# A change to a kernel

A Trainium2 kernel in raw Bass. Each change is traced through the code before it is run; then its result is given, and at the end why.

## The inputs

From the reference program:

~~~python
kernel_name = 'mk_adaln_ffn_d2_seqx_r4_0ea196'
~~~

The reference program's inputs, by name, type and shape:

~~~text
x: float32 [8, 512, 256]
itok_B_0_8: int32 [8]
itok_B_0_7: int32 [8]
L0_cond_W1: float32 [10, 256, 64]
L0_cond_b1: float32 [10, 64]
L0_cond_W2: float32 [10, 64, 256]
L0_cond_b2: float32 [10, 256]
L0_cond_gamma: float32 [10, 256]
L0_cond_beta: float32 [10, 256]
L0_ffn_W1: float32 [1024, 256]
L0_ffn_b1: float32 [1024]
L0_ffn_W2: float32 [256, 1024]
L0_ffn_b2: float32 [256]
L1_cond_weight: float32 [8, 256, 256]
L1_cond_bias: float32 [8, 256]
L1_ffn_w1: float32 [1024, 256]
L1_ffn_conv_w: float32 [1024, 1, 3]
L1_ffn_conv_b: float32 [1024]
L1_ffn_w2: float32 [256, 1024]
~~~

## The kernel

This version passes the check below. Parts that the changes do not touch are left out, as marked.

~~~python
from contextlib import ExitStack
import numpy as np
import concourse.bass as bass
from concourse import mybir
ALU = mybir.AluOpType
ACT = mybir.ActivationFunctionType
AX_X = mybir.AxisListType.X
F32 = mybir.dt.float32
F16 = mybir.dt.float16
BF16 = mybir.dt.bfloat16
I32 = mybir.dt.int32
U16 = mybir.dt.uint16
P = 128
OFFSET = 1536.0
ROUND = float(3 << 22) + 0x6600
QMAX = 127.0
INTEGER = float(3 << 22)
CODE = 128.0
UNIT = 2.0 ** -24
QEPS = 1e-5
LN_EPS = 1e-5
def build_program(nc, t):
    B, S, D = t["x"].shape
    H = t["w1a"].shape[1]
# ... lines 25 to 27 left out
    KD = D // P
    KH = H // P
    TB = S // P
    HS = S // 2
    HH = H // 2
    PAIRS = B * TB // 2
    NW = float(H * D)
    assert TB == 4 and KD == 2 and KH == 8 and S == 512 and A == 64 and B % 2 == 0
    with ExitStack() as ctx:
        def sb(name, shape, dt=F32):
            return ctx.enter_context(nc.sbuf_tensor(name, shape, dt))
        def sem(name):
            return ctx.enter_context(nc.semaphore(name))
        def sems(name, n):
            return [sem(f"{name}{k}") for k in range(n)]
        def wait(eng, s, n):
            if isinstance(n, int) and n <= 0:
                return
            eng.wait_ge(s, n)
        psum = ctx.enter_context(nc.psum_tensor("banks", [P, 8, 512], F32))
        def bank(k, n=1):
            return psum[:, k, :] if n == 1 else psum[:, k:k + n, :]
        def bank16(k, dt):
            return psum[:, k, :].bitcast(dt)
        id32 = sb("id32", [P, P])
# ... lines 53 to 56 left out
        uncode = sb("uncode", [P, P], BF16)
# ... lines 58 to 65 left out
        ws = sb("ws", [P, 4])
# ... lines 67 to 75 left out
        w_up1 = tern[2][:, :].rearrange("p (k h) -> p k h", k=KD)
# ... lines 77 to 87 left out
        dqb = [sb(f"dqb{k}", [P, S]) for k in range(2)]
# ... lines 89 to 138 left out
        s_raw = sems("s_raw", 4)
# ... lines 140 to 143 left out
        s_tern = sems("s_tern", 4)
# ... lines 145 to 150 left out
        s_ldT = sems("s_ldT", 2)
        s_ldcb = sems("s_ldcb", 2)
        s_ldw2 = sems("s_ldw2", 2)
        s_ldx0 = sems("s_ldx0", 2)
        s_ldx = sems("s_ldx", 2)
# ... lines 156 to 166 left out
        s_nmean = sems("s_nmean", PAIR)
        s_ssq = sem("s_ssq")
        s_vare = sem("s_vare")
        s_rstd = sem("s_rstd")
        s_zg = sem("s_zg")
# ... lines 172 to 177 left out
        s_split = sems("s_split", 3)
        s_qc = sem("s_qc")
        s_zT = sem("s_zT")
        s_qT = sem("s_qT")
# ... lines 182 to 188 left out
        s_r1 = sems("s_r1", TB)
        s_q1T = sems("s_q1T", TB)
        s_dn = sem("s_dn")
        s_down = sem("s_down")
        s_x1 = sems("s_x1", PAIR)
# ... lines 194 to 204 left out
        SP2 = S + 2
        amy = sb("amy", [P, TB])
        sy = sb("sy", [P, TB])
# ... lines 208 to 216 stand in the diff
        conv = [raw_all[:, 2 * k:2 * k + 2, :].rearrange("p a (f s) -> p (a f) s", s=S) for k in range(2)]
        r2 = r1
        q2T = [q1T[k][:, :, :].bitcast(U16) for k in range(TB)]
        am2 = [sb(f"am2_{k}", [P, 1]) for k in range(TB)]
# ... lines 221 to 238 left out
        def bank_x(b):
            return 0
# ... lines 241 to 244 left out
        BANK_U = [3, 4, 7]
        KT = KH // 2
        p_ldw = sems("p_ldw", 2)
# ... lines 248 to 252 left out
        p_xT = sems("p_xT", 2)
        p_xTe = sems("p_xTe", 2)
        p_lin = sems("p_lin", 2)
        p_amy = sem("p_amy")
        p_sy = sem("p_sy")
        p_qsy = sem("p_qsy")
# ... lines 259 to 267 stand in the diff
        p_a = sem("p_a")
        p_last = sem("p_last")
        p_mid = sem("p_mid")
        p_first = sem("p_first")
        p_sum = sem("p_sum")
        p_cT = sems("p_cT", TB)
        p_silu = sems("p_silu", TB)
        p_am2 = sem("p_am2")
        p_s2 = sem("p_s2")
        p_qs2 = sems("p_qs2", TB)
        p_r2 = sems("p_r2", TB)
        p_wide = sems("p_wide", 2)
        p_wideT = sems("p_wideT", 2)
        p_wideTe = sems("p_wideTe", 2)
        p_part = sems("p_part", PAIR)
        p_q2T = sems("p_q2T", TB)
        p_dn = sems("p_dn", TB)
        p_o = sems("p_o", PAIR)
        p_st = sems("p_st", 2)
        def item(ap, n):
            return ap[bass.ds(n, 1)].squeeze(0)
        def on(op, b, *k):
            if 0 <= b < B:
                op(b, *k)
# ... lines 292 to 316 left out
        def _(sp):
            sp.dma_start(ids_sb[:, 0:B], t["ids0"]).then_inc(s_ids, 16)
            def load_adapter(b):
# ... lines 320 to 330 left out
                sp.dma_start(cw2[par][A:A + 1, :], t["cb2"][bass.ds(lang, 1), :]).then_inc(s_ldw2[par], 16)
            def load_langs():
                sp.dma_start(langs[:, :], t["ids0"].to_broadcast([L, B])).then_inc(s_langs, 16)
# ... lines 334 to 340 left out
            def transpose1(b, j):
                sp.wait_ge(s_r1[j], b + 1)
                wait(sp, s_dn, tile(b - 1, j))
                sp.dma_start_transpose(q1T[j][:, :, :].bitcast(U16), r1[j][:, :]).then_inc(s_q1T[j], 16)
            def load2(b):
                par = b % 2
                if b == 0:
                    sp.wait_ge(s_ids, 32)
                subj = sp.value_load(ids_sb[0:1, bass.ds(b + B, 1)], min_val=0, max_val=NS - 1)
                wait(sp, p_lin[1], b - 1)
                sp.dma_start(wl1[par][:, :, :], item(wl_all, subj)).then_inc(p_ldw[par], 16)
            def transpose2(b, k):
                sp.wait_ge(p_r2[k], b + 1)
                if b == 0:
                    sp.wait_ge(s_dn, tile(B - 1, k))
                wait(sp, p_dn[k], b)
                sp.dma_start_transpose(q2T[k][:, :, :], r2[k][:, :]).then_inc(p_q2T[k], 16)
# ... lines 358 to 376 stand in the diff
            def store_last(b, k):
                sp.wait_ge(p_part[k // 2], 2 * b + k % 2 + 1)
                sp.dma_start(x_out[b][:, k, :], tokens(b)[:, k, :]).then_inc(p_st[k // 2], 16)
            def slot2(s):
                once(s, B - 4, transpose2, 3, 2)
# ... lines 382 to 390 stand in the diff
                once(s, B - 4, transpose2, 4, 2)
                once(s, B - 2, transpose2, 6, 2)
                once(s, B - 4, transpose2, 4, 3)
# ... lines 394 to 406 left out
            def first():
                load_first_rows(); load_langs(); load_affine(); load_adapter(0); load_weights(0); load_adapter(1)
                load_ids(); load_weights(1); load_adapter(2); load_adapter(3); load_weights(2); load_weights(3)
                load_table(); load_taps(); transpose1(0, 0); transpose1(0, 1); load_adapter(4); load2(0)
                transpose1(0, 2); transpose1(0, 3); load_adapter(5); transpose1(1, 0); load_adapter(6)
                transpose1(1, 1); transpose1(1, 2); transpose1(1, 3); load2(1); transpose1(2, 0); transpose1(2, 1)
# ... lines 413 to 424 stand in the diff
                store_last(7, 1); store_last(7, 2); store_last(7, 3)
            run(first, slot2, ending)
            sp.wait_ge(p_st[0], 16 * (B + 1))
            sp.wait_ge(p_st[1], 16 * (B + 1))
        @block.scalar
        def _(act):
            def load_first_tokens(p):
                act.dma_start(tokens(0)[:, 2 * p:2 * p + 2, :], x_tiles[0][:, 2 * p:2 * p + 2, :]).then_inc(s_ldx0[p], 16)
            def load_identity():
                act.dma_start(id32[:, :], t["ident"]).then_inc(s_ldid, 16)
# ... lines 435 to 440 left out
            def load_bias2():
                act.dma_start(b2f[:, :], t["b2a"].to_broadcast([P, D])).then_inc(s_ldb2, 16)
            act.wait_ge(s_ones, 1)
            act.activation(tiny[:, :], ones[:, 0:1], ACT.Gelu)
            def scaled_weights(n):
                act.wait_ge(s_wsc, 2 * n + 2)
                act.activation(raw[n], raw[n], ACT.Copy, scale=iws[:, n:n + 1], bias=INTEGER).then_inc(s_wround, 1)
            def ternary(n):
                act.wait_ge(s_wclip, n)
                act.activation(tern[n][:, :], raw[n], ACT.Copy, bias=-INTEGER).then_inc(s_tern[n], 1)
            def identities():
                act.wait_ge(s_ldid, 16)
                act.activation(id16[:, :], id32[:, :], ACT.Copy)
                act.activation(idb[:, :], id32[:, :], ACT.Copy).then_inc(s_ident, 1)
# ... lines 455 to 458 left out
            def bias_leading():
                act.wait_ge(s_wsc, 2)
                act.wait_ge(s_ldb1, 48)
                act.activation(bias9b[:, :], b1row[:, :], ACT.Copy, scale=iws[:, 0:1]).then_inc(s_b1, 1)
            def bias_scaled():
                act.wait_ge(s_b1, 1)
                act.activation(b1row[:, :], b1row[:, :], ACT.Copy, scale=iws[:, 0:1]).then_inc(s_b1, 1)
            def bias_middle():
                act.wait_ge(s_b1, 3)
                act.activation(bias9b[64:P, :], b1rest[64:P, :], ACT.Copy).then_inc(s_b1, 1)
# ... lines 469 to 476 left out
            def adapter_hidden(b):
# ... lines 478 to 480 left out
                for h in range(2):
                    rows = slice(h * A, (h + 1) * A)
                    ins = act.activation(hT[0:A, h * HS:(h + 1) * HS], bank(bank_hidden(b))[rows, 0:HS], ACT.Relu,
                                         bias=cb1[b % 2][rows, 0:1])
                ins.then_inc(s_relu, 1)
            def affine_columns():
                act.wait_ge(s_gbc, 1)
                act.activation(affineT[:, :, :], columns, ACT.Copy).then_inc(s_gbT, 1)
            def squares(b, p):
# ... lines 490 to 494 left out
                ins.then_inc(s_ssq, 1)
# ... lines 496 to 501 left out
            def untranspose_z(b, p):
# ... lines 503 to 506 left out
                act.activation(qcT[p][:, :, :].rearrange("p a c -> p (a c)"),
                               bank16(BANK_QT, BF16)[:, 512:768], ACT.Copy).then_inc(s_qT, 1)
            def gelu(b, j):
                p = j // 2
                act.wait_ge(s_up, tile(b, j))
                act.wait_ge(s_dqz, pair(b, p))
                wait(act, *before(s_r1, b, j, 2))
                act.activation(g1[j % 2][:, :], bank(BANK_UP + 2 * (j % 2), 2), ACT.Gelu,
                               scale=dqz[p][:, j % 2:j % 2 + 1]).then_inc(s_gelu, 1)
            def round1(b, j):
                act.wait_ge(s_qs1, tile(b, j))
                wait(act, s_q1T[j], 16 * b)
                act.activation(r1[j][:, :], g1[j % 2][:, :], ACT.Copy, scale=qs1[j % 2][:, 0:1],
                               bias=CODE).then_inc(s_r1[j], 1)
            def dequant_down1(b, k):
                act.wait_ge(s_dn, tile(b, 2 + k))
                act.wait_ge(s_dq1, pair(b, 1))
                wait(act, s_x1[1], b)
                act.activation(down[:, k, :], bank(BANK_DN)[:, k * D:(k + 1) * D], ACT.Copy,
                               scale=dq1[1][:, k:k + 1]).then_inc(s_down, 1)
            def lead(b, k):
                act.wait_ge(p_xT[k], b + 1)
                wait(act, p_lin[k], b)
                act.activation(x2T[:, 2 * k:2 * k + 2, :, :].rearrange("p a k c -> p (a k c)"),
                               bank(bank_x(b)), ACT.Copy).then_inc(p_xTe[k], 1)
            def round_y(b, k):
                wait(act, p_yT, 16 * b)
                act.wait_ge(p_qsy, b + 1)
                for a in range(2):
# ... lines 536 to 546 stand in the diff
                if g == 0:
                    act.wait_ge(s_const, 32)
                    act.wait_ge(p_pad, 1)
                act.activation(bank(BANK_U[g % 3]), apad[:, f, 2:S + 2], ACT.Copy,
                               scale=taps[:, f, 2:3]).then_inc(p_last, 1)
            def silu(b, k):
                act.wait_ge(p_cT[k], b + 1)
                if wide_bits(b, k):
                    act.wait_ge(p_cT[TB - 1], b)
                else:
                    if b == 0 and k < 2:
                        act.wait_ge(s_r1[k + 2], B)
                    wait(act, p_r2[(k + 2) % TB], b + 1 if k >= 2 else b)
                act.activation(silu_out(b, k), bank(bank_c(b, k), 2), ACT.Silu).then_inc(p_silu[k], 1)
            def round2(b, k):
                act.wait_ge(p_qs2[k], b + 1)
                if b == 0:
                    act.wait_ge(s_q1T[k], 16 * B)
                wait(act, p_q2T[k], 16 * b)
                act.activation(r2[k][:, :], silu_out(b, k), ACT.Copy, scale=qs2[k][:, 0:1],
                               bias=CODE).then_inc(p_r2[k], 1)
            def round_wide(k):
                act.wait_ge(p_qs2[k], B)
                act.activation(wide[k][:, 0:HH], silu_out(B - 1, k)[:, 0:HH], ACT.Copy, scale=qs2[k][:, 0:1],
                               bias=ROUND).then_inc(p_wide[0], 1)
            def untranspose_wide(k):
                act.wait_ge(p_wideT[0], k - 1)
                wait(act, p_dn[k], B - 1)
                act.activation(wideT[k][:, 0:KT, :].rearrange("p f c -> p (f c)"),
                               bank16(BANK_W[k, 0], F16)[:, 0:KT * P], ACT.Copy, bias=-OFFSET).then_inc(p_wideTe[0], 1)
            def dequant2(b, k):
                act.wait_ge(p_dn[k], b + 1)
                act.wait_ge(p_dq2, pair(b, k // 2))
                wait(act, p_o[k // 2], b)
                act.activation(down2_out[:, k, :], bank(BANK_D2)[:, (k % 2) * D:(k % 2 + 1) * D], ACT.Copy,
                               scale=dq2[k // 2][:, k % 2:k % 2 + 1]).then_inc(p_part[k // 2], 1)
            def slot2(s):
                on(silu, s - 2, 0)
                on(round2, s - 3, 3)
                on(last_tap, s - 1, 3)
                on(last_tap, s - 1, 4)
                on(silu, s - 2, 1)
# ... lines 589 to 600 stand in the diff
                on(round2, s - 2, 1)
                on(last_tap, s, 0)
                on(silu, s - 2, 3)
                on(last_tap, s, 1)
                on(last_tap, s, 2)
                on(dequant2, s - 2, 0)
                on(lead, s + 1, 1)
            def first():
# ... lines 609 to 622 left out
                squares(5, 1); round_z(4, 1); ternary(3); gelu(3, 2); untranspose_z(4, 0); dequant_down1(2, 0)
                load_tokens(7); gelu(3, 3); squares(6, 0); dequant_down1(2, 1); untranspose_z(4, 1); adapter_hidden(7)
                round_z(5, 0); gelu(4, 0); squares(6, 1); gelu(4, 1); gelu(4, 2); round_z(5, 1); untranspose_z(5, 0)
                dequant_down1(3, 0); squares(7, 0); gelu(4, 3); dequant_down1(3, 1); untranspose_z(5, 1); gelu(5, 0)
                lead(0, 0); gelu(5, 1); round_z(6, 0); lead(0, 1); squares(7, 1); untranspose_z(6, 0); gelu(5, 2)
# ... lines 628 to 640 stand in the diff
                round_wide(2); dequant2(6, 3); untranspose_wide(2); round_wide(3); untranspose_wide(3)
            run(first, slot2, ending)
        @block.gpsimd
        def _(pool):
# ... lines 645 to 648 left out
            pool.memset(uncode[:, :], -CODE * UNIT).then_inc(s_uncode, 1)
# ... lines 650 to 658 left out
            def bias_table():
                pool.wait_ge(s_ldid, 16)
                pool.tensor_tensor(subjects[:, :], id32[:, 32:32 + NS], id32[:, 64:64 + NS], ALU.add).then_inc(s_subj, 1)
                pool.wait_ge(s_subj, 1)
                pool.tensor_tensor(subjects[:, :], subjects[:, :], id32[:, 96:96 + NS], ALU.add).then_inc(s_subj, 1)
# ... lines 664 to 672 left out
            def negative_mean(b, p):
                pool.wait_ge(s_xx, pair(b, p))
                wait(pool, s_ssq, pair(b - 1, p))
                wait(pool, s_zg, pair(b - 1, p))
                pool.tensor_scalar(nmean[p][:, :], sums[p][:, :], -1.0 / D, 0.0, ALU.mult, ALU.add) \
                    .then_inc(s_nmean[p], 1)
            def inverse_deviation(b, p):
                pool.wait_ge(s_ssq, pair(b, p))
# ... lines 681 to 685 left out
            def residual(b, p):
# ... lines 687 to 690 left out
                pool.tensor_tensor(xs[:, n, :, :], xs[:, n, :, :],
                                   b2f[:, :].unsqueeze(1).to_broadcast([P, 2, D]), ALU.add).then_inc(s_xb, 1)
            def split_scales(b, p):
# ... lines 694 to 696 left out
                pool.tensor_copy(parts[0], qsz[p][:, :].unsqueeze(2).to_broadcast([P, 2, 3])).then_inc(s_split[0], 1)
# ... lines 698 to 700 left out
                pool.tensor_copy(parts[1], qsr1[:, :].unsqueeze(2).to_broadcast([P, 2, 3])).then_inc(s_split[2], 1)
                pool.wait_ge(s_split[2], pair(b, p))
                pool.tensor_tensor(parts[2], qsr1[:, :].unsqueeze(2).to_broadcast([P, 2, 3]),
                                   qc[:, :, 1:2, 1].to_broadcast([P, 2, 3]), ALU.subtract).then_inc(s_qc, 1)
            def scale_of_up1(b, p):
# ... lines 706 to 709 left out
                pool.tensor_scalar(dqz[p][:, :], sz[p][:, :], ws[:, 0:1], 0.0, ALU.mult, ALU.add).then_inc(s_dqz, 1)
# ... lines 711 to 725 left out
            def add_down1(b):
# ... lines 727 to 729 left out
                pool.tensor_tensor(xs[:, n, :, :], xs[:, n, :, :], down[:, :, :], ALU.add).then_inc(s_x1[1], 1)
            def column_sums(n):
                w = w_dn0 if n == 1 else w_dn1
                pool.wait_ge(s_tern[n], 1)
                wait(pool, s_colsum, n // 2)
                pool.tensor_tensor(colpart[:, :, :], w[:, 0:4, :], w[:, 4:8, :], ALU.add).then_inc(s_colpart, 1)
                pool.wait_ge(s_colpart, n)
                pool.tensor_tensor(colpart[:, 0:2, :], colpart[:, 0:2, :], colpart[:, 2:4, :], ALU.add) \
                    .then_inc(s_colpart, 1)
# ... lines 739 to 747 stand in the diff
                pool.tensor_scalar(dq2[p][:, :], s2[p][:, :], ws[:, 3:4], 1.0 if wide_bits(b, 2 * p) else 1.0 / UNIT,
                                   ALU.mult, ALU.mult) \
                    .then_inc(p_dq2, 1)
            def middle_tap(b, f):
                pool.wait_ge(p_a, KH * b + f + 1)
                if b == 0:
                    pool.wait_ge(s_const, 32)
                    pool.wait_ge(s_tern[3], 1)
                    pool.wait_ge(s_wsum, 4)
                if f < TURNED:
                    wait(pool, p_sum, TB * b + f // 2 - 1)
                    out = mid[f // 2 % 2][:, f % 2, :]
                else:
                    wait(pool, p_cT[TB - 1], b - 1)
                    out = mid_last[b % 2][:, :]
                pool.tensor_scalar(out, apad[:, f, 1:S + 1], taps[:, f, 1:2],
                                   convb[:, f:f + 1], ALU.mult, ALU.add).then_inc(p_mid, 1)
            def tap_sum(b, q):
                c = conv[b % 2]
                n = min(2, TURNED - 2 * q)
                pool.wait_ge(p_first, KH * b + 2 * q + n)
                pool.wait_ge(p_mid, KH * b + 2 * q + n)
                pool.tensor_tensor(c[:, 2 * q:2 * q + n, :], c[:, 2 * q:2 * q + n, :],
                                   mid[q % 2][:, 0:n, :], ALU.add).then_inc(p_sum, 1)
            def round2(b, k):
                pool.wait_ge(p_qs2[k], b + 1)
                if b == 0:
                    pool.wait_ge(s_q1T[k], 16 * B)
                wait(pool, p_q2T[k], 16 * b)
                pool.tensor_scalar(r2[k][:, :], silu_out(b, k), qs2[k][:, 0:1], CODE, ALU.mult, ALU.add) \
                    .then_inc(p_r2[k], 1)
# ... lines 779 to 848 left out
        def _(dve):
# ... lines 850 to 854 left out
            def weight_scale(n):
# ... lines 856 to 861 left out
                dve.reciprocal(iws[:, n:n + 1], ws[:, n:n + 1]).then_inc(s_wsc, 1)
            def ternary(n):
# ... lines 864 to 867 left out
                dve.scalar_tensor_tensor(out=tern[n][:, :], in0=raw[n], scalar=thr[:, n:n + 1],
                                         in1=lowb, op0=ALU.is_gt, op1=ALU.subtract).then_inc(s_tern[n], 1)
# ... lines 870 to 872 left out
            def add_adapted(b, p):
# ... lines 874 to 878 left out
                wait(dve, s_zg, pair(b - 1, p))
                wait(dve, s_ssq, pair(b - 1, p))
# ... lines 881 to 886 left out
            def centre(b, p):
# ... lines 888 to 893 left out
                ins.then_inc(s_zg, 1)
            def normalise(b, p):
                dve.wait_ge(s_zg, pair(b, p))
# ... lines 897 to 917 left out
            def absmax1(b, j):
                dve.wait_ge(s_gelu, tile(b, j))
                dve.tensor_reduce(am1[j % 2][:, :], g1[j % 2][:, :], AX_X, ALU.max, apply_absolute_value=True) \
                    .then_inc(s_am1, 1)
            def scale1(b, j):
                dve.wait_ge(s_am1, tile(b, j))
                wait(dve, s_dq1, pair(b - 1, j // 2))
                dve.tensor_scalar(s1[j // 2][:, j % 2:j % 2 + 1], am1[j % 2][:, :], QEPS, 1.0 / QMAX, ALU.max, ALU.mult) \
                    .then_inc(s_s1, 1)
            def inverse1(b, j):
                dve.wait_ge(s_s1, tile(b, j))
                wait(dve, *before(s_r1, b, j, 2))
                dve.reciprocal(qs1[j % 2][:, :], s1[j // 2][:, j % 2:j % 2 + 1]).then_inc(s_qs1, 1)
            def final1(b, k):
                dve.wait_ge(s_dn, tile(b, k))
                dve.wait_ge(s_xb, pair(b, 0))
                dve.wait_ge(s_dq1, pair(b, 0))
                dve.scalar_tensor_tensor(out=xs[:, PAIR * b, k, :], in0=bank(BANK_DN)[:, k * D:(k + 1) * D],
                                         scalar=dq1[0][:, k:k + 1], in1=xs[:, PAIR * b, k, :],
                                         op0=ALU.mult, op1=ALU.add).then_inc(s_x1[0], 1)
            def pads():
                dve.wait_ge(s_const, 32)
                dve.memset(apad[:, :, 0:1], 0.0)
                dve.memset(apad[:, :, S + 1:S + 2], 0.0).then_inc(p_pad, 1)
# ... lines 942 to 945 left out
            def scale_y(b):
                wait(dve, p_dqy, b)
# ... lines 948 to 951 left out
            def inverse_y(b):
                dve.wait_ge(p_sy, b + 1)
                wait(dve, p_ry[0], b)
                wait(dve, p_ry[1], b)
# ... lines 956 to 965 stand in the diff
                wait(dve, p_cT[TB - 1], b - 1)
                dve.scalar_tensor_tensor(out=conv[b % 2][:, f, :], in0=apad[:, f, 0:S],
                                         scalar=taps[:, f, 0:1], in1=bank(BANK_U[(KH * b + f) % 3]),
                                         op0=ALU.mult, op1=ALU.add).then_inc(p_first, 1)
# ... lines 970 to 978 left out
            def inverse2(b, k):
                dve.wait_ge(p_s2, TB * b + k + 1)
                wait(dve, p_r2[k], b)
                dve.reciprocal(qs2[k][:, :], s2[k // 2][:, k % 2:k % 2 + 1]).then_inc(p_qs2[k], 1)
            def final2(b, k):
                dve.wait_ge(p_dn[k], b + 1)
                dve.wait_ge(p_dq2, pair(b, k // 2))
                dve.scalar_tensor_tensor(out=tokens(b)[:, k, :], in0=bank(BANK_D2)[:, (k % 2) * D:(k % 2 + 1) * D],
                                         scalar=dq2[k // 2][:, k % 2:k % 2 + 1], in1=tokens(b)[:, k, :],
                                         op0=ALU.mult, op1=ALU.add).then_inc(p_part[k // 2], 1)
            def untranspose_wide(k):
                dve.wait_ge(p_wideT[1], k - 1)
                wait(dve, p_dn[k], B - 1)
                dve.tensor_scalar(wideT[k][:, KT:KH, :].rearrange("p f c -> p (f c)"),
                                  bank16(BANK_W[k, 1], F16)[:, 0:KT * P], OFFSET, None, ALU.subtract).then_inc(p_wideTe[1], 1)
# ... lines 994 to 1026 left out
            def first():
# ... lines 1028 to 1053 left out
                normalise(6, 1); absmax_z(6, 1); absmax1(5, 0); inverse_z(6, 0); final1(4, 0); scale1(5, 0)
                absmax1(5, 1); inverse1(5, 0); centre(7, 0); scale_z(6, 1); scale1(5, 1); inverse_z(6, 1)
                final1(4, 1); normalise(7, 0); inverse1(5, 1); absmax1(5, 2); absmax_z(7, 0); scale1(5, 2)
                scale_z(7, 0); inverse1(5, 2); inverse_z(7, 0); centre(7, 1); normalise(7, 1); absmax_z(7, 1)
                absmax1(5, 3); scale1(5, 3); inverse1(5, 3); scale_z(7, 1); absmax1(6, 0); scale1(6, 0)
# ... lines 1059 to 1065 stand in the diff
                first_tap(0, 5); inverse1(7, 2); absmax_y(2, 0); scale1(7, 3); first_tap(0, 6); first_tap(0, 7)
                absmax_y(2, 1); dequant(1, 0); dequant(1, 1); dequant(1, 2); inverse1(7, 3); scale_y(2)
                first_tap(1, 0); inverse_y(2); first_tap(1, 1); dequant(1, 3); first_tap(1, 2); absmax2(0, 0)
                scale2(0, 0); final1(7, 0); first_tap(1, 3); dequant(1, 4); dequant(1, 5); inverse2(0, 0)
                dequant(1, 6); first_tap(1, 4); absmax2(0, 1); final1(7, 1); scale2(0, 1); absmax2(0, 2)
# ... lines 1071 to 1081 left out
        def _(pe):
# ... lines 1083 to 1138 left out
            def transpose_z(b, p):
                if b == 0:
                    pe.wait_ge(s_ident, 2)
                pe.wait_ge(s_rz, pair(b, p))
                pe.wait_ge(s_qc, pair(b, p))
                wait(pe, s_qT, pair(b, p - 1))
                r16 = rz[:, :, :].bitcast(F16)
                for k in range(2):
                    for c in range(KD):
                        pe.transpose(bank16(BANK_QT, F16)[:, (k * KD + c) * P:(k * KD + c + 1) * P],
                                     r16[:, k, 2 * c * P:2 * (c + 1) * P:2], id16[:, :])
                for k in range(2):
                    ins = pe.transpose(bank16(BANK_QT, BF16)[:, 512 + k * P:512 + (k + 1) * P],
                                       qc[:, k, :, :].rearrange("p i j -> p (i j)"), idb[:, :])
                ins.then_inc(s_zT, 1)
            def up1(b, j):
                p, k = j // 2, j % 2
                if b == 0:
                    pe.wait_ge(s_tern[0], 1)
                    pe.wait_ge(s_b1, 5)
                    if j > 0:
                        pe.wait_ge(s_wsc, 4)
                    if j < 2:
                        pe.wait_ge(s_xx, pair(j, 1))
                pe.wait_ge(s_qT, pair(b, p))
                wait(pe, s_gelu, tile(b, j - 2))
                for m in range(2):
                    o = bank(BANK_UP + 2 * k + m)
                    for c in range(KD):
                        pe.matmul(o, qT[p][:, k, c, :], w_up0[:, c, m * 512:(m + 1) * 512], start=(c == 0), stop=False)
                    ins = pe.matmul(o, qcT[p][:, k, :], bias9b[:, m * 512:(m + 1) * 512], start=False, stop=True)
                ins.then_inc(s_up, 1)
            def down1(b, j):
                k = j % 2
                if b == 0:
                    pe.wait_ge(s_tern[1], 1)
                    pe.wait_ge(s_uncode, 1)
                    pe.wait_ge(s_colsum, 1)
                pe.wait_ge(s_q1T[j], 16 * (b + 1))
                if j == 0:
                    wait(pe, s_down, 2 * b)
                elif j <= 2:
                    pe.wait_ge(s_x1[0], 2 * b + j)
                else:
                    pe.wait_ge(s_down, 2 * b + 1)
                o = bank(BANK_DN)[:, k * D:(k + 1) * D]
                for c in range(KH):
                    pe.matmul(o, q1T[j][:, c, :].bitcast(F16), w_dn0[:, c, :], start=(c == 0), stop=False)
                ins = pe.matmul(o, uncode[:, :], colsum[1][:, :], start=False, stop=True)
                ins.then_inc(s_dn, 1)
            def transpose_x(b, k):
                pe.wait_ge(s_x1[k], 2 * b + 2 if k == 0 else b + 1)
                if k == 0:
# ... lines 1192 to 1198 stand in the diff
                    for j in range(KD):
                        c = (a * KD + j) * P
                        ins = pe.transpose(bank(bank_x(b))[:, c:c + P], tokens(b)[:, 2 * k + a, j * P:(j + 1) * P],
                                           id32[:, :])
                ins.then_inc(p_xT[k], 1)
            def linear(b, k):
                par = b % 2
                pe.wait_ge(p_xTe[k], b + 1)
                pe.wait_ge(p_ldw[par], 16 * (b // 2 + 1))
                if k == 0:
                    if b == 0:
# ... lines 1210 to 1215 stand in the diff
                    pe.wait_ge(s_ids, 32)
                    pe.wait_ge(s_subj, 2)
                    pe.wait_ge(s_table, 4)
                subj = pe.value_load(ids_sb[0:1, bass.ds(b + B, 1)], min_val=0, max_val=NS - 1)
                for a in range(2):
                    for j in range(KD):
                        pe.matmul(bank(bank_y(b, k))[:, a * D:(a + 1) * D], x2T[:, 2 * k + a, j, :],
                                        wl1[par][:, j, :], start=(j == 0), stop=False)
                    ins = pe.matmul(bank(bank_y(b, k))[:, a * D:(a + 1) * D],
# ... lines 1225 to 1240 stand in the diff
                    pe.wait_ge(p_sum, TB * (b + 1))
                    pe.wait_ge(p_first, KH * (b + 1))
                    pe.wait_ge(p_mid, KH * (b + 1))
                    if b == 0:
                        pe.wait_ge(s_gelu, tile(B - 1, TB - 1))
                if b < B - 1:
                    if k == 0:
                        wait(pe, p_silu[TB - 1], b)
                    else:
                        pe.wait_ge(p_silu[k - 1], b + 1)
                elif k == 0:
                    pe.wait_ge(p_silu[TB - 1], b)
                elif k == 1:
                    pe.wait_ge(p_first, KH * B)
# ... lines 1255 to 1266 left out
            def down2(b, k):
# ... lines 1268 to 1282 left out
                else:
                    pe.wait_ge(p_q2T[k], 16 * (b + 1))
                    for f in range(KH):
                        pe.matmul(o, q2T[k][:, f, :].bitcast(F16), w_dn1[:, f, :], start=(f == 0), stop=False)
                    ins = pe.matmul(o, uncode[:, :], colsum[3][:, :], start=False, stop=True)
                ins.then_inc(p_dn[k], 1)
# ... lines 1289 to 1295 stand in the diff
                    pe.wait_ge(p_ry[0], B)
                else:
                    pe.wait_ge(p_silu[2], B)
                bits = wide[k][:, :].bitcast(F16)
# ... lines 1300 to 1304 left out
            def keep_busy2(i):
                for _ in range(2):
                    pe.matmul(bank(2)[:, 0:P], ones[:, :], ones[:, :], start=True, stop=True)
# ... lines 1308 to 1314 stand in the diff
                on(transpose_x, s + 1, 1)
                on(up, s, 2)
                on(down2, s - 2, 0)
                on(linear, s + 1, 0)
                on(transpose_conv, s - 1, 0)
                on(up, s, 3)
                on(up, s, 4)
                on(linear, s + 1, 1)
                on(transpose_conv, s - 1, 1)
                on(up, s, 5)
# ... lines 1325 to 1331 stand in the diff
                adapter_out(1, 1); weight_total(1); keep_busy(4); keep_busy(5); transpose_z(0, 0); adapter_in(2)
                keep_busy(6); affine_rows(1); adapter_out(2, 0); up1(0, 0); up1(0, 1); keep_busy(7); transpose_z(0, 1)
                adapter_out(2, 1); keep_busy(8); up1(0, 2); up1(0, 3); affine_rows(2); weight_total(2); keep_busy(9)
                keep_busy(10); adapter_in(3); keep_busy(11); transpose_z(1, 0); adapter_out(3, 0); down1(0, 0)
                up1(1, 0); transpose_z(1, 1); adapter_out(3, 1); up1(1, 1); weight_total(3); down1(0, 1)
# ... lines 1337 to 1339 left out
                down1(1, 3); adapter_out(5, 1); transpose_z(3, 1); up1(3, 0); up1(3, 1); affine_rows(5); adapter_in(6)
                down1(2, 0); adapter_out(6, 0); transpose_z(4, 0); down1(2, 1); up1(3, 2); adapter_out(6, 1)
                up1(3, 3); down1(2, 2); up1(4, 0); down1(2, 3); transpose_z(4, 1); adapter_in(7); down1(3, 0)
                affine_rows(6); adapter_out(7, 0); up1(4, 1); down1(3, 1); up1(4, 2); transpose_z(5, 0); up1(4, 3)
                down1(3, 2); adapter_out(7, 1); down1(3, 3); up1(5, 0); transpose_z(5, 1); transpose_x(0, 0)
# ... lines 1345 to 1359 stand in the diff
                keep_busy2(5); transpose_wide(3, 0); down2(7, 2); transpose_wide(3, 1); down2(7, 3)
            run(first, slot2, ending)
def kernel(x, itok_B_0_8, itok_B_0_7, L0_cond_W1, L0_cond_b1, L0_cond_W2, L0_cond_b2, L0_cond_gamma,
# ... lines 1363 to 1369 left out
    B, S, D = x.shape
# ... lines 1371 to 1401 left out
~~~

## The check

Each version is built for the chip and then run in the instruction-level simulator with its race detector on. The run must end, and the outputs must be finite and agree with the reference within bounds. A version can fail by a data race, a semaphore race, a deadlock, NaN or inf, wrong values, a read of memory that it has not written, or a refusal by the build. The simulator fills memory that was never written with NaN and refuses most reads of bytes that still belong to an earlier tile.

## Change 1, to the kernel above

~~~diff
--- before.py
+++ after.py
@@ -208,9 +208,8 @@
         qsy = sb("qsy", [P, TB])
         dqy = sb("dqy", [P, TB])
         ry = sb("ry", [P, TB, D], U16)
-        ryT = sb("ryT", [P, TB, KD, P], U16)
-        yT = [sb(f"yT{k}", [P, TB, KD, P], BF16) for k in range(2)]
-        dqy_rows = nc.dram_tensor("dqy_rows", [B, S], F32, kind="Internal").ap()
+        ryT = [sb(f"ryT{k}", [P, TB, KD, P], U16) for k in range(2)]
+        low_up = sb("low_up", [P, KH])
         mid_last = [sb(f"mid_last{k}", [P, S]) for k in range(2)]
         TURNED = KH - 1
         apad = sb("apad", [P, KH, SP2])
@@ -259,9 +258,10 @@
         p_dqy = sem("p_dqy")
         p_ry = sems("p_ry", 2)
         p_yT = sem("p_yT")
-        p_yTe = sem("p_yTe")
-        p_row = sem("p_row")
-        p_dqb = sems("p_dqb", 2)
+        p_bc = sem("p_bc")
+        p_bce = sem("p_bce")
+        p_low = sem("p_low")
+        p_lowe = sem("p_lowe")
         p_pad = sem("p_pad")
         s_uncode = sem("s_uncode")
         p_up = sem("p_up")
@@ -358,19 +358,9 @@
             def transpose_y(b):
                 sp.wait_ge(p_ry[0], b + 1)
                 sp.wait_ge(p_ry[1], b + 1)
-                wait(sp, p_yTe, b)
-                sp.dma_start_transpose(ryT[:, :, :, :].rearrange("p k j c -> p (k j) c"),
+                wait(sp, p_up, KH * (b - 1))
+                sp.dma_start_transpose(ryT[b % 2][:, :, :, :].rearrange("p k j c -> p (k j) c"),
                                        ry[:, :, :].rearrange("p k d -> p (k d)")).then_inc(p_yT, 16)
-            def store_scales(b):
-                sp.wait_ge(p_dqy, b + 1)
-                sp.dma_start(dqy_rows[b].rearrange("(k p) -> p k", p=P), dqy[:, :], allow_slow_non_contiguous=True).then_inc(p_row, 16)
-            def load_scales(b):
-                sp.wait_ge(p_row, 16 * (b + 1))
-                if b == 0:
-                    sp.wait_ge(s_zg, PAIRS)
-                    sp.wait_ge(s_ssq, PAIRS)
-                wait(sp, p_a, KH * (b - 1))
-                sp.dma_start(dqb[b % 2][:, :], dqy_rows[bass.ds(b, 1), :].to_broadcast([P, S])).then_inc(p_dqb[b % 2], 16)
             def store2(b, p):
                 sp.wait_ge(p_o[p], b + 1)
                 sp.dma_start(x_out[b][:, 2 * p:2 * p + 2, :], tokens(b)[:, 2 * p:2 * p + 2, :]).then_inc(p_st[p], 16)
@@ -382,9 +372,7 @@
                 once(s, B - 4, transpose2, 3, 3)
                 on(store2, s - 5, 1)
                 on(store2, s - 4, 0)
-                on(store_scales, s + 2)
                 on(transpose_y, s + 2)
-                on(load_scales, s + 2)
                 on(transpose2, s, 0)
                 on(transpose2, s, 1)
                 once(s, B - 3, transpose2, 5, 2)
@@ -413,12 +401,12 @@
                 load_adapter(7); transpose1(2, 2); transpose1(2, 3); transpose1(3, 0); transpose1(3, 1)
                 transpose1(3, 2); transpose1(3, 3); transpose1(4, 0); transpose1(4, 1); transpose1(4, 2)
                 transpose1(4, 3); transpose1(5, 0); transpose1(5, 1); transpose1(5, 2); transpose1(5, 3); load2(2)
-                store_scales(0); transpose1(6, 0); transpose1(6, 1); transpose_y(0); load_scales(0); transpose1(6, 2)
-                transpose1(6, 3); transpose1(7, 0); load2(3); store_scales(1); transpose_y(1); load_scales(1)
-                transpose1(7, 1); transpose1(7, 2); load2(4); store_scales(2); transpose_y(2); transpose1(7, 3)
-                load_scales(2); transpose2(0, 0); load2(5); transpose2(0, 1); transpose2(0, 2); store_scales(3)
-                transpose2(0, 3); transpose_y(3); load_scales(3); transpose2(1, 0); transpose2(1, 1); transpose2(1, 2)
-                transpose2(1, 3); store_scales(4); transpose_y(4); load2(6); load_scales(4); transpose2(2, 0)
+                transpose1(6, 0); transpose1(6, 1); transpose_y(0); transpose1(6, 2)
+                transpose1(6, 3); transpose1(7, 0); load2(3); transpose_y(1)
+                transpose1(7, 1); transpose1(7, 2); load2(4); transpose_y(2); transpose1(7, 3)
+                transpose2(0, 0); load2(5); transpose2(0, 1); transpose2(0, 2)
+                transpose2(0, 3); transpose_y(3); transpose2(1, 0); transpose2(1, 1); transpose2(1, 2)
+                transpose2(1, 3); transpose_y(4); load2(6); transpose2(2, 0)
                 transpose2(2, 1); transpose2(2, 2); transpose2(2, 3); load2(7)
             def ending():
                 store2(4, 1); store2(5, 0); store2(5, 1); store2(6, 0); store_last(7, 0); store2(6, 1)
@@ -536,11 +524,13 @@
                     ins = act.activation(ry[:, 2 * k + a, :], bank(bank_y(b, k))[:, a * D:(a + 1) * D], ACT.Copy,
                                          scale=qsy[:, 2 * k + a:2 * k + a + 1], bias=CODE)
                 ins.then_inc(p_ry[k], 1)
-            def lead_q(b):
-                act.wait_ge(p_yT, 16 * (b + 1))
-                wait(act, p_up, KH * (b - 1))
-                act.activation(yT[b % 2][:, :, :, :].rearrange("p k j c -> p (k j c)"),
-                               ryT[:, :, :, :].rearrange("p k j c -> p (k j c)"), ACT.Copy, bias=-CODE).then_inc(p_yTe, 1)
+            def lead_scales(b):
+                act.wait_ge(p_bc, b + 1)
+                if b == 0:
+                    act.wait_ge(s_zg, PAIRS)
+                    act.wait_ge(s_ssq, PAIRS)
+                wait(act, p_a, KH * (b - 1))
+                act.activation(dqb[b % 2][:, :], bank(bank_x(b)), ACT.Copy).then_inc(p_bce, 1)
             def last_tap(b, f):
                 g = KH * b + f
                 act.wait_ge(p_a, g + 1)
@@ -589,12 +579,12 @@
                 on(round_y, s, 0)
                 on(round_y, s, 1)
                 on(dequant2, s - 3, 1)
+                on(lead_scales, s)
                 on(last_tap, s - 1, 5)
                 on(round2, s - 2, 0)
                 on(last_tap, s - 1, 6)
                 on(dequant2, s - 3, 2)
                 on(silu, s - 2, 2)
-                on(lead_q, s)
                 on(last_tap, s - 1, 7)
                 on(lead, s + 1, 0)
                 on(dequant2, s - 3, 3)
@@ -628,13 +618,13 @@
                 round_z(6, 1); dequant_down1(4, 0); gelu(5, 3); untranspose_z(6, 1); dequant_down1(4, 1); gelu(6, 0)
                 round_z(7, 0); gelu(6, 1); round_y(0, 0); round_y(0, 1); gelu(6, 2); untranspose_z(7, 0)
                 round_z(7, 1); dequant_down1(5, 0); gelu(6, 3); gelu(7, 0); dequant_down1(5, 1); untranspose_z(7, 1)
-                lead_q(0); gelu(7, 1); lead(1, 0); gelu(7, 2); last_tap(0, 0); last_tap(0, 1); lead(1, 1)
-                last_tap(0, 2); last_tap(0, 3); round_y(1, 0); last_tap(0, 4); round_y(1, 1); last_tap(0, 5)
-                lead(2, 0); gelu(7, 3); dequant_down1(6, 0); last_tap(0, 6); lead(2, 1); lead_q(1)
+                lead_scales(0); gelu(7, 1); lead(1, 0); gelu(7, 2); last_tap(0, 0); last_tap(0, 1); lead(1, 1)
+                last_tap(0, 2); last_tap(0, 3); round_y(1, 0); last_tap(0, 4); round_y(1, 1); lead_scales(1); last_tap(0, 5)
+                lead(2, 0); gelu(7, 3); dequant_down1(6, 0); last_tap(0, 6); lead(2, 1)
                 dequant_down1(6, 1); last_tap(0, 7); last_tap(1, 0); last_tap(1, 1); last_tap(1, 2); silu(0, 0)
-                round_y(2, 0); round_y(2, 1); last_tap(1, 3); lead(3, 0); silu(0, 1); last_tap(1, 4); round2(0, 0)
+                round_y(2, 0); round_y(2, 1); lead_scales(2); last_tap(1, 3); lead(3, 0); silu(0, 1); last_tap(1, 4); round2(0, 0)
                 silu(0, 2); last_tap(1, 5); last_tap(1, 6); lead(3, 1); round2(0, 1); dequant_down1(7, 0); silu(0, 3)
-                last_tap(1, 7); lead_q(2); dequant_down1(7, 1); last_tap(2, 0); dequant2(0, 0); last_tap(2, 1)
+                last_tap(1, 7); dequant_down1(7, 1); last_tap(2, 0); dequant2(0, 0); last_tap(2, 1)
                 last_tap(2, 2)
             def ending():
                 round2(6, 3); silu(7, 0); silu(7, 1); dequant2(6, 1); silu(7, 2); silu(7, 3); dequant2(6, 2)
@@ -739,9 +729,9 @@
                 pool.wait_ge(s_colpart, n + 1)
                 pool.tensor_tensor(colsum[n][:, :], colpart[:, 0, :], colpart[:, 1, :], ALU.add).then_inc(s_colsum, 1)
             def spread_of_up(b):
-                wait(pool, p_row, 16 * b)
+                wait(pool, p_bc, b)
                 pool.wait_ge(p_sy, b + 1)
-                pool.tensor_scalar(dqy[:, :], sy[:, :], ws[:, 2:3], 0.0, ALU.mult, ALU.add).then_inc(p_dqy, 1)
+                pool.tensor_scalar(dqy[:, :], sy[:, :], ws[:, 2:3], 1.0 / UNIT, ALU.mult, ALU.mult).then_inc(p_dqy, 1)
             def scale_of_down(b, p):
                 wait(pool, p_part[p], 2 * b)
                 pool.wait_ge(p_s2, tile(b, 2 * p + 1))
@@ -956,10 +946,16 @@
                 dve.reciprocal(qsy[:, :], sy[:, :]).then_inc(p_qsy, 1)
             def dequant(b, f):
                 dve.wait_ge(p_up, KH * b + f + 1)
-                dve.wait_ge(p_dqb[b % 2], 16 * (b // 2 + 1))
+                dve.wait_ge(p_bce, b + 1)
+                if b == 0 and f == 0:
+                    dve.wait_ge(p_lowe, 1)
                 wait(dve, p_mid, KH * (b - 1) + f + 1)
-                dve.tensor_tensor(apad[:, f, 1:S + 1], bank(BANK_U[(KH * b + f) % 3]), dqb[b % 2][:, :], ALU.mult) \
-                    .then_inc(p_a, 1)
+                dve.scalar_tensor_tensor(out=apad[:, f, 1:S + 1], in0=bank(BANK_U[(KH * b + f) % 3]),
+                                         scalar=low_up[:, f:f + 1], in1=dqb[b % 2][:, :],
+                                         op0=ALU.add, op1=ALU.mult).then_inc(p_a, 1)
+            def low_copy():
+                dve.wait_ge(p_low, 1)
+                dve.tensor_copy(low_up[:, :], bank(2)[:, 0:KH]).then_inc(p_lowe, 1)
             def first_tap(b, f):
                 dve.wait_ge(p_last, KH * b + f + 1)
                 dve.wait_ge(p_a, KH * b + f + 1)
@@ -1059,7 +1055,7 @@
                 absmax_y(0, 0); inverse_z(7, 1); inverse1(6, 0); absmax_y(0, 1); final1(5, 0); scale_y(0)
                 inverse_y(0); absmax1(6, 1); scale1(6, 1); inverse1(6, 1); final1(5, 1); absmax1(6, 2); scale1(6, 2)
                 inverse1(6, 2); absmax1(6, 3); scale1(6, 3); inverse1(6, 3); absmax1(7, 0); scale1(7, 0)
-                inverse1(7, 0); final1(6, 0); absmax1(7, 1); final1(6, 1); scale1(7, 1); dequant(0, 0); inverse1(7, 1)
+                inverse1(7, 0); final1(6, 0); absmax1(7, 1); final1(6, 1); scale1(7, 1); low_copy(); dequant(0, 0); inverse1(7, 1)
                 dequant(0, 1); first_tap(0, 0); dequant(0, 2); first_tap(0, 1); absmax_y(1, 0); first_tap(0, 2)
                 dequant(0, 3); absmax_y(1, 1); scale_y(1); inverse_y(1); dequant(0, 4); first_tap(0, 3); dequant(0, 5)
                 dequant(0, 6); first_tap(0, 4); absmax1(7, 2); dequant(0, 7); absmax1(7, 3); scale1(7, 2)
@@ -1192,7 +1188,7 @@
                     if b == 0:
                         pe.wait_ge(s_xx, PAIRS)
                     else:
-                        pe.wait_ge(p_ry[1], b)
+                        pe.wait_ge(p_bce, b)
                 else:
                     pe.wait_ge(p_xTe[0], b + 1)
                 for a in range(2):
@@ -1210,6 +1206,7 @@
                         pe.wait_ge(s_z, PAIRS)
                     elif b == 1:
                         pe.wait_ge(s_qT, PAIRS)
+                        pe.wait_ge(p_lowe, 1)
                     else:
                         pe.wait_ge(p_ry[0], b)
                 if b == 0 and k == 0:
@@ -1225,16 +1222,32 @@
                                     subjects[:, bass.ds(subj, 1)].to_broadcast([P, P]), table[:, :],
                                     start=False, stop=True)
                 ins.then_inc(p_lin[k], 1)
+            def spread_scales(b):
+                pe.wait_ge(p_dqy, b + 1)
+                pe.wait_ge(p_ry[1], b + 1)
+                for k in range(TB):
+                    ins = pe.transpose(bank(bank_x(b))[:, k * P:(k + 1) * P],
+                                       dqy[:, k:k + 1].to_broadcast([P, P]), id32[:, :])
+                ins.then_inc(p_bc, 1)
+            def low_columns():
+                pe.wait_ge(s_tern[2], 1)
+                pe.wait_ge(s_uncode, 1)
+                pe.wait_ge(s_qT, PAIRS)
+                for f in range(KH):
+                    for k in range(KD):
+                        ins = pe.matmul(bank(2)[:, f:f + 1], w_up1[:, k, f * P:(f + 1) * P], uncode[:, 0:1],
+                                        start=(k == 0), stop=(k == KD - 1))
+                ins.then_inc(p_low, 1)
             def up(b, f):
                 if b == 0 and f == 0:
                     pe.wait_ge(s_gelu, tile(B - 1, TB - 2))
                     pe.wait_ge(s_tern[2], 1)
-                pe.wait_ge(p_yTe, b + 1)
+                pe.wait_ge(p_yT, 16 * (b + 1))
                 g = KH * b + f
                 wait(pe, p_first, g - 2)
                 for k in range(KD):
                     ins = pe.matmul(bank(BANK_U[g % 3]), w_up1[:, k, f * P:(f + 1) * P],
-                                    yT[b % 2][:, :, k, :], start=(k == 0), stop=(k == KD - 1))
+                                    ryT[b % 2][:, :, k, :].bitcast(F16), start=(k == 0), stop=(k == KD - 1))
                 ins.then_inc(p_up, 1)
             def transpose_conv(b, k):
                 if k == 0:
@@ -1289,7 +1302,7 @@
             def transpose_wide(k, h):
                 pe.wait_ge(p_wide[h], k - 1)
                 if (k, h) == (2, 0):
-                    pe.wait_ge(p_ry[1], B)
+                    pe.wait_ge(p_bce, B)
                 elif (k, h) == (2, 1):
                     pe.wait_ge(p_first, KH * B)
                 elif (k, h) == (3, 0):
@@ -1308,7 +1321,9 @@
             def slot2(s):
                 on(up, s - 1, 7)
                 on(down2, s - 3, 2)
+                on(spread_scales, s)
                 on(down2, s - 3, 3)
+                on(transpose_x, s + 1, 0)
                 on(transpose_conv, s - 2, 3)
                 on(up, s, 0)
                 on(up, s, 1)
@@ -1325,7 +1340,6 @@
                 on(down2, s - 2, 1)
                 on(up, s, 6)
                 on(transpose_conv, s - 1, 2)
-                on(transpose_x, s + 2, 0)
             def first():
                 keep_busy(0); adapter_in(0); affine_columns(); affine_rows(0); adapter_out(0, 0); adapter_out(0, 1)
                 weight_total(0); adapter_in(1); keep_busy(1); keep_busy(2); keep_busy(3); adapter_out(1, 0)
@@ -1345,15 +1359,14 @@
                 up1(5, 1); down1(4, 0); up1(5, 2); affine_rows(7); transpose_x(0, 1); down1(4, 1); transpose_z(6, 0)
                 up1(5, 3); down1(4, 2); up1(6, 0); down1(4, 3); up1(6, 1); transpose_z(6, 1); linear(0, 0)
                 linear(0, 1); down1(5, 0); up1(6, 2); down1(5, 1); transpose_z(7, 0); up1(6, 3); down1(5, 2)
-                up1(7, 0); transpose_x(1, 0); transpose_z(7, 1); down1(5, 3); up1(7, 1); down1(6, 0); up1(7, 2)
-                down1(6, 1); transpose_x(1, 1); up(0, 0); up(0, 1); up(0, 2); linear(1, 0); up(0, 3); linear(1, 1)
-                up(0, 4); up(0, 5); up1(7, 3); down1(6, 2); up(0, 6); transpose_x(2, 0); transpose_x(2, 1); up(0, 7)
+                up1(7, 0); spread_scales(0); transpose_z(7, 1); down1(5, 3); up1(7, 1); down1(6, 0); up1(7, 2)
+                down1(6, 1); transpose_x(1, 0); transpose_x(1, 1); up(0, 0); up(0, 1); up(0, 2); low_columns(); linear(1, 0); up(0, 3); linear(1, 1)
+                up(0, 4); up(0, 5); up1(7, 3); down1(6, 2); up(0, 6); spread_scales(1); transpose_x(2, 0); transpose_x(2, 1); up(0, 7)
                 linear(2, 0); down1(6, 3); linear(2, 1); up(1, 0); up(1, 1); up(1, 2); transpose_conv(0, 0); up(1, 3)
-                down1(7, 0); transpose_conv(0, 1); up(1, 4); up(1, 5); transpose_x(3, 0); down1(7, 1); up(1, 6)
+                down1(7, 0); transpose_conv(0, 1); up(1, 4); up(1, 5); spread_scales(2); transpose_x(3, 0); down1(7, 1); up(1, 6)
                 transpose_x(3, 1); transpose_conv(0, 2); linear(3, 0); up(1, 7); down1(7, 2); transpose_conv(0, 3)
                 linear(3, 1); down1(7, 3); up(2, 0); up(2, 1); down2(0, 0); up(2, 2); transpose_conv(1, 0); up(2, 3)
                 down2(0, 1); up(2, 4); transpose_conv(1, 1); up(2, 5); transpose_conv(1, 2); up(2, 6)
-                transpose_x(4, 0)
             def ending():
                 transpose_conv(7, 3); keep_busy2(0); down2(6, 2); keep_busy2(1); keep_busy2(2); down2(6, 3)
                 keep_busy2(3); transpose_wide(2, 0); down2(7, 0); transpose_wide(2, 1); keep_busy2(4); down2(7, 1)
~~~

### Trace

1. Hunks in order.
- Buffers: `ryT` becomes two U16 buffers, `low_up` [P,8] is new, and `yT` and the DRAM `dqy_rows` go.
- Semaphores: `p_bc`, `p_bce`, `p_low`, `p_lowe` replace `p_yTe`, `p_row`, `p_dqb`.
- SP: `transpose_y` waits on `p_up`; `store_scales` and `load_scales` go, from the lists too.
- ACT: `lead_q` goes; `lead_scales` copies bank 0 to `dqb[b % 2]`.
- Pool: `dqy` gains 1/UNIT and waits on `p_bc`.
- DVE: `dequant` becomes add-then-multiply; `low_copy` is new.
- PE: `transpose_x`, `linear` and `transpose_wide` waits change; `spread_scales` and `low_columns` are new; `up` reads `ryT` as F16; `transpose_x(s+1, 0)` moves.

2. Arithmetic. Is the offset removed exactly once? `ry` holds n+128 as U16; read as F16 this is a subnormal, (n+128)·2^-24. `up` yields Σw(n+128)·2^-24. `uncode` is -128·2^-24 = -2^-17, exact in BF16, so `low_columns` yields -128·2^-24·Σw over both k. `op0=ALU.add` leaves Σwn·2^-24, and `op1=ALU.mult` by `dqy`, now times 2^24, restores the scale. Column f of `low_up` has output partition m for channel f·128+m, the same partition as `up`. The values agree.

3. Layout. `transpose(out, dqy[:, k:k+1].to_broadcast([P, P]), id32)` gives out[i, j] = dqy[j, k], at columns k·128+j. That is the old `(k p)` token order. `ryT[:, :, k, :]` is [P,4,128], 512 columns in the same order. All of bank 0 (2 KiB) is written by the four transposes before `p_bc`.

4. Operands. BF16 weights with an F16 moving operand: `down1` already pairs `q1T...bitcast(F16)` with a `tern` view, so the mix of dtypes is taken either way round. A step-0 stationary operand already exists in `subjects[...].to_broadcast([P, P])`. `dequant` has one PSUM tensor and one SBUF tensor, within the Trainium skill's PSUM rule of at most one PSUM tensor input on VectorE. In `low_columns` each f finishes k=0,1 before the next `start`, so the bank-wide clearing of bits hurts no open group.

5. `ryT` lifetime. `transpose_y(b)` waits `p_up >= 8(b-1)`: b=2 needs 8, all of `up(0, .)`, the last readers of buffer 0; b=7 needs 48, all of `up(5, .)`. `up(b)` waits `p_yT >= 16(b+1)`. Could a later transfer fill the count early? `round_y(b+1)` waits `p_yT >= 16(b+1)`, and `transpose_y(b+1)` needs that round, so one is in flight at a time. Closed.

6. Bank 0. The old `transpose_x(b,0)` waited `p_ry[1] >= b`, so `bank_y(., 1)` presumably lies in bank 0 (its definition is left out). `spread_scales(b)` waits `p_ry[1] >= b+1`, so `round_y(b,1)` has read it. `lead_scales(b)` reads after `p_bc >= b+1`; `transpose_x(b+1,0)` waits `p_bce >= b+1`. `transpose_wide(2,0)` waits `p_bce >= 8`, after the last read. The removed `p_ry[1]` waits are implied through the spread.

7. `dqy` and `dqb`. Pool rewrites `dqy` for b after `p_bc >= b`, when spread b-1 has read it. `lead_scales(2)` overwrites `dqb[0]` after `p_a >= 8`, all of `dequant(0, .)`. The old `s_zg`, `s_ssq` waits moved along with the b=0 writer, and ACT order carries them to b=1. `dequant(b)` waits `p_bce >= b+1`. Each count has a single producer engine.

8. Bank 2. `low_columns` waits `s_qT >= 16`; `linear(1,0)` had that same wait, and adds `p_lowe`. Does QT sit in bank 2? `BANK_QT` is left out; `keep_busy2` and the paired waits fit it. `low_copy` reads after `p_low`; `low_up` is read under `p_lowe >= 1`. Nothing printed writes bank 2 between.

9. Deadlock at the start. ACT reaches `lead_scales(0)` after `untranspose_z(7,1)`, which needs PE's `transpose_z(7,1)`, placed after `spread_scales(0)`. That spread needs `round_y(0,1)`, earlier on ACT, and `p_dqy` 1 from Pool (its list is left out). `transpose_x(1,0)` then has `p_bce` 1. `up(0,0)` needs `gelu(7,2)`, behind `lead(1,0)` on ACT, which PE's preceding `transpose_x(1,0)` feeds. `up(0,1)` and `up(0,2)` have no `p_first` wait (g-2 <= 0), so `low_columns` is reached. DVE's `low_copy` follows `scale1(7,1)`, needing `gelu(7,1)`, already passed. `last_tap(0,0)` and `(0,1)` then run, `lead(1,1)` follows, and `linear(1,1)` gets its operand. No loop.

10. Next trips. `spread_scales(1)` follows `up(0,6)`, needing `p_first` 4, thus `last_tap(0,3)`, which precedes `lead_scales(1)` on ACT. `down1(6,2)` before it needs `transpose1(6,2)`, which SP issues before `load2(3)`, whose `p_lin[1]` wait of 2 is met by `linear(1,1)`. `spread_scales(2)` follows `up(1,5)`, needing `p_first` 11, thus `last_tap(1,2)`, ahead of `lead_scales(2)`. `silu(0,0)`, between them on ACT, needs `transpose_conv(0,0)`, ahead of `up(1,3)` on PE. Progress holds.

11. Steady slot s=4. PE: `up(3,7)` needs `p_first` 29, `first_tap(3,4)`, and `last_tap(3,4)` is ahead of `lead_scales(4)`. `down2(1,2)` needs D2 free; ACT's `dequant2(1,0)` closed the previous slot. ACT's `dequant2(1,1)`, before `lead_scales(4)`, needs `down2(1,1)`, also from the previous slot. Does the later `transpose_x(5,0)`, now before `transpose_conv(2,3)`, hold anything ACT needs first? `silu(2,0)` and `silu(2,1)` need conv transposes 0 and 1 of slot 3 only. `lead(5,0)` comes after `lead_scales(4)`. For s=3 `transpose_x(4,0)` was dropped from `first` and is supplied by the slot. At s=7, `on` drops `transpose_x(8,0)`, and `spread_scales(7)` still runs.

12. Pool. Can `spread_of_up(b)` waiting `p_bc >= b` block PE? In the printed DVE list `scale_y(2)` follows `dequant(1,0)`, which needs `p_bce` 2, so `p_bc` 2 is already there when `p_sy` 3 arrives. For b=1, `scale_y(1)` follows `dequant(0,0)`. Pool's wait adds nothing there. The later DVE slots are left out.

13. Weighing. No fault was found. The riskiest new access is the scale spread into bank 0, shared with `transpose_x` and `bank_y`; `pe.wait_ge(p_ry[1], b + 1)` and `pe.wait_ge(p_bce, b)` close it on both sides. What remains open are the left-out bank constants and the Pool and DVE slot orders. The forecast is that the version passes.

Verdict before the run: it passes the check (chance of passing: 84 in 100).

### Result

The version passed the check.

## Why change 1 passed

A near version deadlocked:

~~~text
DeadlockException: Deadlock detected!
simulate(): machine quiescent with 13 timeline(s) still parked — deadlock:
  Core 0: ACT waits for PE, PE waits for ACT.
  Core 0: ACT is stuck at I-1290 (EventSemaphore, just before kernel.py:533): p_bc (Sem204) is 3 and must be >= 4. PE I-5796 (Matmult, kernel.py:1229) would add 1, but comes 21 instructions after I-5772, where PE is stuck; 4 more instructions would add to it.
  Core 0: PE is stuck at I-5772 (Matmult, kernel.py:1197): p_bce (Sem205) is 3 and must be >= 4. ACT I-1291 (Activation, kernel.py:533) would add 1, but comes 1 instruction after I-1290, where ACT is stuck; 4 more instructions would add to it.
[cut]
~~~

From that version to this one:

~~~diff
--- before.py
+++ after.py
@@ -1368,5 +1368,4 @@
                 linear(3, 1); down1(7, 3); up(2, 0); up(2, 1); down2(0, 0); up(2, 2); transpose_conv(1, 0); up(2, 3)
                 down2(0, 1); up(2, 4); transpose_conv(1, 1); up(2, 5); transpose_conv(1, 2); up(2, 6)
-                transpose_x(4, 0)
             def ending():
                 transpose_conv(7, 3); keep_busy2(0); down2(6, 2); keep_busy2(1); keep_busy2(2); down2(6, 3)
~~~

The delicate point is the order on the PE queue around bank 0. `transpose_x(b, 0)` now waits `pe.wait_ge(p_bce, b)`, and that count comes from `lead_scales(b - 1)` on ACT. It in turn waits `p_bc`, which only `spread_scales(b - 1)` on PE raises. So on the PE queue each spread must be issued before the next block's `transpose_x(…, 0)`.

The printed lists keep this. `spread_scales(0)`, `(1)` and `(2)` precede `transpose_x(1, 0)`, `(2, 0)` and `(3, 0)`. In the slot `on(spread_scales, s)` precedes `on(transpose_x, s + 1, 0)`. With `up(2, 6)` ending `first` and `on(up, s - 1, 7)` opening the slot, the first slot is s = 3, so block 4 is served after `spread_scales(3)`.

The near version still had `transpose_x(4, 0)` at the end of PE's `first`. There PE is stuck at I-5772 with `p_bce` 3, needing 4. ACT is stuck at I-1290 with `p_bc` 3, needing 4. The missing increment, I-5796, comes 21 instructions later on the stuck PE queue: likely the last transpose of `spread_scales(3)`. Removing that one call breaks the cycle. The deciding rule comes from the code and the message: a wait cannot be met by an instruction queued behind it on the same engine.

On a chip. No chip run of this version is shown, and a pass in the simulator leaves that open.

The trace in hindsight. The forecast was right. Steps 6, 9, 10 and 11 decided it; step 11 saw that `transpose_x(4, 0)` "was dropped from `first` and is supplied by the slot", though it did not say that keeping the call would deadlock.

One side statement in step 11 is false: "ACT's `dequant2(1,0)` closed the previous slot". At s = 3 `on(dequant2, s - 2, 0)` is followed by `on(lead, s + 1, 1)`, so `lead(4, 1)` closes it. The conclusion stands.

Steps 6 and 8 rested on the left-out `bank_y` and `BANK_QT`, step 4 on an inference from `down1` for mixed dtypes, and step 12 on left-out DVE slots. The pass settles these doubts for the simulator only.

To carry over. When a wait on one engine is changed to a count that returns through another engine, check in every list, the hand-written prologue and the slot loop, that the call which starts the round trip is issued before the call that waits for it. A call left over from the old prefetch distance is enough to deadlock.
